# A change to a kernel

A Trainium2 kernel in raw Bass. Each change is traced through the code before it is run; then its result is given, and at the end why.

## The inputs

The reference program's inputs, by name, type and shape:

~~~text
L0_attn_x: float32 [4, 1024, 256]
L0_attn_w_q: float32 [256, 256]
L0_attn_w_k: float32 [256, 64]
L0_attn_w_v: float32 [256, 64]
L0_attn_w_o: float32 [256, 256]
L0_attn_attn_norm_w: float32 [256]
L0_attn_moe_norm_w: float32 [256]
L0_attn_gate_w: float32 [256, 8]
L0_attn_w1: float32 [8, 256, 128]
L0_attn_w3: float32 [8, 256, 128]
L0_attn_w2: float32 [8, 128, 256]
L0_ffn_gate_w: float32 [704, 256]
L0_ffn_up_w: float32 [704, 256]
L0_ffn_down_w: float32 [256, 704]
L0_ffn_gate_s: float32 [704]
L0_ffn_up_s: float32 [704]
L0_ffn_down_s: float32 [256]
~~~

## The kernel

This version passes the check below. Parts that the changes do not touch are left out, as marked.

~~~python
from contextlib import ExitStack
import numpy as np
import concourse.bass as bass
from concourse import mybir
P = 128
F32 = mybir.dt.float32
F32R = mybir.dt.float32r
BF16 = mybir.dt.bfloat16
ALU = mybir.AluOpType
ACT = mybir.ActivationFunctionType
AX_X = mybir.AxisListType.X
B, L, D = 4, 1024, 256
NH, NKV, HD = 16, 4, 16
NE, INTER = 8, 128
# ... lines 15 to 18 left out
TILES = L // P
CH = 512
CHUNKS = L // CH
CT = CH // P
KD = D // P
FM = -(-FI // P)
# ... lines 25 to 29 left out
TERMS = [(0, 0), (0, 1), (1, 0), (1, 1), (0, 2), (2, 0)]
SROWS = len(TERMS) * HD
MROWS = 3
QH = NH // 2
VW = 32
def smax_units(c):
    units = []
    for qt in range(c * CT, (c + 1) * CT):
        for k0 in range(0, (qt + 1) * P, CH):
            kn = min(CH, (qt + 1) * P - k0)
            n = min(GH, CH // kn)
            units += [(qt, list(range(j, j + n)), k0, kn) for j in range(0, GH, n)]
    return units
GROUPS = [(g, c) for c in range(CHUNKS) for g in range(NKV)]
def turn_of(g, c):
    return c * NKV + g
def attention_plan():
# ... lines 47 to 56 left out
    steps = [(g, c, kt) for g, c in GROUPS for kt in range((c + 1) * CT)]
    cost = [(300 + CH - max(0, kt - c * CT) * P) if (g, c, kt) <= LAST_MAX or c == 0 or g < LAST_MAX[0] else 0
            for g, c, kt in steps]
    total, spent = sum(cost), 0
    for (g, c, kt), w in zip(steps, cost):
        before = GROUPS[turn_of(g, c) - 1] if (g, c) != (0, 0) else None
        plan.append(("score", g, c, kt))
        if kt:
# ... lines 65 to 71 stand in the diff
        spent += w
        if (g, c, kt) == LAST_ROW:
            plan.append(last_row)
    plan.append(("value", NKV - 1, CHUNKS - 1, CHUNKS * CT - 1))
    plan.append(("turn", NKV - 1, CHUNKS - 1))
    return plan
LEAD = 41
MROW_BEHIND = 4
LAST_MAX = (NKV - 2, 1, 4)
LAST_ROW = (NKV - 2, 1, 5)
# ... lines 82 to 99 stand in the diff
    (8, "b"): [("stats", 0)], (9, "b"): [("add", 0), ("norm", 0)], (10, "b"): [("stats", 1), ("xt", 0)],
    (11, "b"): [("xt", 1)], (12, "b"): [("norm", 1)], (13, "b"): [("xt", 2)], (14, "a"): [("finish", 0, 0)],
    (14, "b"): [("xt", 3)], (15, "a"): [("finish", 0, 1)],
}
# ... lines 104 to 124 left out
    def __init__(self, sem, per, base=0):
        self.sem, self.per, self.base = sem, per, base
    def at(self, b, k):
        return b * self.per + (k + self.base)
def build(nc, x, w_q, w_k, w_v, w_o, attn_w, moe_w, gate_w, w1, w3, w2,
# ... lines 130 to 136 left out
    N_HALF = NKV * CHUNKS
# ... lines 138 to 145 left out
    with ctx:
        def sb(name, shape, dt):
            return ctx.enter_context(nc.sbuf_tensor(name, shape, dt))
        def sem(name):
            return ctx.enter_context(nc.semaphore(name))
        def count(name, per, base=0):
            return Count(sem(name), per, base)
# ... lines 153 to 155 left out
        wo = pair("wo", [P, KD, D])
        wg1 = pair("wg1", [P, KD, NE, INTER])
        wu3 = pair("wu3", [P, KD, NE, INTER])
        wd2 = pair("wd2", [P, NE, D])
# ... lines 160 to 162 left out
        fdown = pair("fdown", [P, FM, D])
# ... lines 164 to 173 left out
        pick = sb("pick", [P, NE, P], BF16)
        cos_t = sb("cos_t", [P, TILES, HD], F32)
        sin_t = sb("sin_t", [P, TILES, HD], F32)
        ramp = sb("ramp", [P, CT, NE], F32)
        half_neg = sb("half_neg", [P, 8], F32)
        xr = sb("xr", [P, 4, D], F32)
# ... lines 180 to 187 left out
        gsil = sb("gsil", [P, TILES, D], F32)
# ... lines 189 to 192 left out
        mpart = sb("mpart", [P, 2, CT, MROWS, GH], BF16)
        rden = sb("rden", [P, CT, GH], F32)
        mv2 = sb("mv2", [P, 2, CT, 2], F32)
        r2 = sb("r2", [P, 2, CT], F32)
        ptmp2 = sb("ptmp2", [P, 2, CT], F32)
        rt = sb("rt", [P, 8, CT, NE], F32)
        rs = sb("rs", [P, 10, CT], F32)
        cpart = sb("cpart", [P, CT, 3, NE], BF16)
        cT = sb("cT", [P, CHUNKS, CH], BF16)
        mrow = cT[0:GH * MROWS, :, :]
        def shared(*stages):
            made, sizes = [], []
            for stage in stages:
                with ExitStack() as here:
                    got, size = [], 0
                    for name, shape, dt in stage:
                        got.append(here.enter_context(nc.sbuf_tensor(name, shape, dt)))
                        size += int(np.prod(shape[1:])) * (2 if dt == BF16 else 4)
                made.append(got)
# ... lines 212 to 227 stand in the diff
        ((ao, ot), (qk, ra, rb, rr)) = shared(
            [("ao", [P, TILES, D], F32), ("ot", [P, 2, CH], F32)],
            [("qk", [P, 2, QK], F32), ("ra", [P, 2, QK], F32), ("rb", [P, 4, QK], F32),
             ("rr", [P, 3, P], F32)])
        low_row = sgf[0:1, 0, 0:P]
        gsT = gsil[:, :, :].rearrange("p t d -> p (t d)").rearrange("p (k l) -> p k l", k=KD)
        aoT, gu, hd, hmT = [aoT_hi, aoT_lo], [gu_hi, gu_lo], [hd_hi, hd_lo], [hmT_hi, hmT_lo]
        ps_spare = ctx.enter_context(nc.psum_tensor("ps_spare", [P, 2, 512], F32))
        ps_main = ctx.enter_context(nc.psum_tensor("ps_main", [P, 4, 512], F32))
        ps_acc = ctx.enter_context(nc.psum_tensor("ps_acc", [P, 2, 512], F32))
# ... lines 238 to 245 left out
        w_lo_done = sem("w_lo_done")
# ... lines 247 to 258 left out
        ra_done = count("ra_done", TILES)
# ... lines 260 to 272 left out
        flo_done = count("flo_done", CHUNKS * FM)
        fd_ps = count("fd_ps", CHUNKS * FM)
        gsil_done = count("gsil_done", CHUNKS)
        gt_ps = count("gt_ps", 2 * CHUNKS)
        gmul_done = count("gmul_done", 2 * CHUNKS, 1)
# ... lines 278 to 284 stand in the diff
        N_DIAG = NKV * CHUNKS * CT
        tri_done = count("tri_done", 2 * N_DIAG)
        pv_done = count("pv_done", N_STEP)
        ot_done = count("ot_done", N_HALF)
# ... lines 289 to 292 left out
        x1_done = count("x1_done", 2 * CHUNKS)
        st2_done = count("st2_done", CHUNKS)
        r2_done = count("r2_done", CHUNKS)
        hm_done = count("hm_done", CHUNKS)
        hmt_ps = count("hmt_ps", CHUNKS * KD)
        hmhi_done = count("hmhi_done", CHUNKS * KD)
        hmlo_done = count("hmlo_done", CHUNKS * KD)
# ... lines 300 to 307 left out
        N_EX = CHUNKS * NE
# ... lines 309 to 318 left out
        fin_done = count("fin_done", 2 * CHUNKS, 1)
        out_sem = count("out_sem", 16 * 2 * CHUNKS, 1)
# ... lines 321 to 326 left out
        staged = [
# ... lines 328 to 330 left out
            ("fdown", fdown, FM * D, None),
            ("wo", wo, KD * D, None),
            ("wgate", wgate, KD * P, "norm_m"),
            ("wg1", wg1, KD * NE * INTER, "norm_m"),
            ("wu3", wu3, KD * NE * INTER, "norm_m"),
            ("wd2", wd2, NE * D, None),
        ]
        LOADS = {"wqkv": 3, "fgate": 1, "fup": 1, "fdown": 2, "wo": 1, "wgate": 1,
                 "wg1": KD, "wu3": KD, "wd2": 1}
        SLOT_OF = {name: n % SLOTS for n, (name, *_) in enumerate(staged)}
# ... lines 341 to 368 left out
        def gate_bank(c, u):
            return ps_main[:, 2 + u, :] if c else ps_spare[:, 1, :]
        def side(kind, c, n=0):
            if c:
# ... lines 373 to 379 stand in the diff
                eng.wait_ge(consts, 1)
            eng.wait_ge(sem, value)
        block = ctx.enter_context(nc.Block())
        @block.sync
        def _(sp):
# ... lines 385 to 405 left out
            for n, (name, _, cols, _) in enumerate(staged):
                s = stage_w[:, n % SLOTS, 0:cols]
# ... lines 408 to 430 left out
                elif name == "wo":
                    sp.dma_start(s.rearrange("p (k n) -> p k n", k=KD), w_o.rearrange("(k p) n -> p k n", p=P)).then_inc(i, 16)
                elif name == "wgate":
                    sp.wait_ge(consts, 4)
                    sp.dma_start(s.rearrange("p (k n) -> p k n", k=KD)[:, :, 0:NE],
                                 gate_w.rearrange("(k p) n -> p k n", p=P)).then_inc(i, 16)
                elif name in ("wg1", "wu3"):
                    w = w1 if name == "wg1" else w3
                    v = s.rearrange("p (k e n) -> p k e n", k=KD, e=NE)
                    for k in range(KD):
                        sp.dma_start(v[:, k, :, :], w[:, k * P:(k + 1) * P, :].rearrange("e p n -> p e n")).then_inc(i, 16)
                else:
                    sp.dma_start(s.rearrange("p (e n) -> p e n", e=NE), w2.rearrange("e p n -> p e n")).then_inc(i, 16)
            def load_x(b, n, last):
                if n < 4:
                    wait_apart(sp, fin_done.sem, fin_done.at(b, 0))
# ... lines 447 to 449 left out
                else:
                    wait_apart(sp, fin_done.sem, fin_done.at(b, (n - 2 * TILES - 4) // 2 + 1))
# ... lines 452 to 456 left out
            def body(b, last):
                for n in range(4):
                    load_x(b, n, last)
                sp.wait_ge(w_lo_done, len(staged))
                wait_apart(sp, fin_done.sem, fin_done.at(b, 0))
                wait_apart(sp, out_sem.sem, out_sem.at(b, 0))
                for c in range(CHUNKS):
                    wait_apart(sp, parts_out.sem, parts_out.at(b, (c + 1) * CT))
                    for a in range(2):
                        for t, (qp, kp) in enumerate(TERMS):
                            r, x = slice(t * HD, (t + 1) * HD), slice(c * CH, (c + 1) * CH)
                            if a == 0:
                                sp.dma_start(ks[r, :, x], qkT[P - NKV * HD:P, 3 * kp + 2, x])\
                                    .then_inc(stack_in[a][c].sem, 16)
                            sp.dma_start(qs[r, c, a * QH:(a + 1) * QH, :], qkT[:, 3 * qp + a, x])\
                                .then_inc(stack_in[a][c].sem, 16)
                for s in plan:
                    if s[0] == "mrow":
                        _, g, c = s
                        sp.wait_ge(max_used.sem, max_used.at(b, spare[s] + 1))
                        sp.dma_start(qs[SROWS:SROWS + MROWS, c, g * GH:(g + 1) * GH, :],
                                     mrow[:, g % 2, :]).then_inc(mrow_in[g % 2].sem, 16)
                for n in range(4, 2 * TILES + 4):
                    load_x(b, n, last)
                for i in range(0, TILES, 2):
                    wait_apart(sp, fin_done.sem, fin_done.at(b, i // 2 + 1))
                    if i < 4:
                        load_x(b, 2 * TILES + 4 + i, last)
                        load_x(b, 2 * TILES + 5 + i, last)
# ... lines 486 to 494 stand in the diff
            def stage(name, k):
                return stage_w[:, SLOT_OF[name], 0:k * (FIP if k == KD else D)].rearrange("p (k n) -> p k n", k=k)
            for name in ("fgate", "fup"):
                nc.gpsimd.memset(stage(name, KD)[:, :, FI:FIP], 0.0)
# ... lines 499 to 524 left out
            nc.gpsimd.memset(identb[:, :], 0.0).then_inc(out_sem.sem, 1)
            nc.gpsimd.memset(causal[:, :], 0.0).then_inc(fin_done.sem, 1)
# ... lines 527 to 533 left out
            for part in range(3):
                link(nc.gpsimd.affine_select(out=pick[:, :, :], in_=pick[:, :, :], compare_op=ALU.not_equal, fill=1.0,
                                             base=-part * NE, pattern=[[-1, NE], [0, P]], channel_multiplier=1))
            nc.gpsimd.iota(ramp[:, :, :], pattern=[[0, CT], [-1, NE]], base=NE, channel_multiplier=0,
                           allow_small_or_imprecise_dtypes=True).then_inc(consts, 1)
            pool.wait_ge(w_lo_done, SLOT_OF["wgate"] + 1)
            nc.gpsimd.memset(stage_w[:, SLOT_OF["wgate"], 0:KD * P], 0.0).then_inc(consts, 1)
            pool.wait_ge(w_lo_done, len(staged))
            pool.wait_ge(small_in, 16 * 7)
            def body(b):
# ... lines 544 to 548 left out
                def rope(i):
# ... lines 550 to 553 left out
                    for o, s in zip(blocks(ra[:, i % 2, :]), blocks(qk[:, i % 2, :])):
                        last = nc.gpsimd.tensor_tensor(o, s, cos.to_broadcast(list(o.shape)), ALU.mult)
                    last.then_inc(ra_done.sem, 1)
                def pool_side(steps):
                    for kind, *at in steps:
                        if kind == "r2":
# ... lines 560 to 563 left out
                            link(nc.gpsimd.tensor_scalar(ptmp2[:, c, :], ptmp2[:, c, :], EPS, None, ALU.add))
                            nc.gpsimd.tensor_tensor(r2[:, c, :], ptmp2[:, c, :], half_neg[:, 0:CT], ALU.pow)\
                                .then_inc(r2_done.sem, 1)
                        elif kind == "stats":
# ... lines 568 to 586 stand in the diff
                        pool.wait_ge(fd_ps.sem, fd_ps.at(b, j - 1))
                    nc.gpsimd.tensor_tensor(hd_lo[:, j % 2, :], sgf[:, j % 2, :], hd_hi[:, j % 2, :].bitcast(F32),
                                            ALU.subtract).then_inc(flo_done.sem, 1)
                for s in late:
                    pool_side([s])
                    if s[0] == "score" and s[3] >= s[2] * CT:
                        for pr in range(2):
                            n = 2 * order[s] + pr
                            wait_apart(pool, exp_done.sem, exp_done.at(b, n + 1))
                            v = pexp[:, n % 4, :, 0:P]
# ... lines 597 to 599 left out
                for n in range(N_EX):
                    pool_side(BESIDE_EXPERTS.get((n, "a"), []))
                    pool.wait_ge(mhi_done.sem, mhi_done.at(b, n + 1))
                    if n >= 3:
                        pool.wait_ge(md_ps.sem, md_ps.at(b, n - 2))
                    nc.gpsimd.tensor_tensor(gu_lo[:, n % 3, :], sgm[:, n % 2, :], gu_hi[:, n % 3, :].bitcast(F32),
# ... lines 606 to 612 stand in the diff
            def take_norm(b, q, bank):
                c, k = divmod(q, KD)
                act.wait_ge(xt_ps.sem, xt_ps.at(b, q + 1))
                nc.scalar.activation(xnT[0][:, k, c * CH:(c + 1) * CH], ps_spare[:, bank, :], ACT.Copy)\
                    .then_inc(xhi_done.sem, 1)
            def high(n):
                name, halves, cols, _ = staged[n]
                act.wait_ge(w_in[n % SLOTS], landed(name))
                for o, i, factor in split_views(name, halves[0], stage_w[:, n % SLOTS, 0:cols]):
# ... lines 622 to 636 left out
            def body(b):
                def take_qkv(i):
                    act.wait_ge(qkv_ps.sem, qkv_ps.at(b, i + 1))
                    if i >= 2:
                        act.wait_ge(ra_done.sem, ra_done.at(b, i - 1))
# ... lines 642 to 657 left out
                def ffn_tail(c):
                    act.wait_ge(fd_ps.sem, fd_ps.at(b, (c + 1) * FM))
                    if c == 0:
                        wait_apart(act, fin_done.sem, fin_done.at(b, 0))
                    for k in range(KD):
                        last = nc.scalar.activation(gsT[:, k, c * CH:(c + 1) * CH], ps_acc[:, k, :], ACT.Silu,
# ... lines 664 to 668 left out
                for j in range(CHUNKS * FM):
# ... lines 670 to 679 left out
                    if j >= 2:
                        act.wait_ge(flo_done.sem, flo_done.at(b, j - 1))
                    nc.scalar.activation(sgf[:, j % 2, :], ps_main[:, j % 2, :], ACT.Silu, scale=scale_g[:, m:m + 1])\
# ... lines 683 to 690 left out
                    nc.scalar.activation(hd_hi[:, j % 2, :], sgf[:, j % 2, :], ACT.Copy).then_inc(fhi_done.sem, 1)
# ... lines 692 to 695 left out
                def act_side(steps):
                    for kind, *at in steps:
                        if kind == "ao":
# ... lines 699 to 702 left out
                            nc.scalar.activation(aoT[0][:, k, :], side("ao", c, k), ACT.Copy)\
                                .then_inc(aohi_done.sem, 1)
                        elif kind == "hmt":
                            c, k = at
                            act.wait_ge(hmt_ps.sem, hmt_ps.at(b, c * KD + k + 1))
                            nc.scalar.activation(hmT[0][:, k, c * CH:(c + 1) * CH], side("hmt", c, k),
                                                 ACT.Copy).then_inc(hmhi_done.sem, 1)
                        elif kind == "lg":
                            c, = at
                            act.wait_ge(lg_ps.sem, lg_ps.at(b, c + 1))
                            nc.scalar.activation(lgT[:, c, :], side("lg", c)[0:NE, :], ACT.Copy)\
                                .then_inc(lg_out.sem, 1)
                        elif kind == "e":
# ... lines 716 to 718 left out
                        elif kind == "ct_out":
                            c, = at
                            act.wait_ge(ct_ps.sem, ct_ps.at(b, c + 1))
                            nc.scalar.activation(cT[0:3 * NE, c, :],
                                                 side("ct", c)[0:3 * NE, :].bitcast(BF16)[:, 0:CH], ACT.Copy)\
                                .then_inc(ct_done.sem, 1)
                        elif kind == "xt":
                            take_norm(b, at[0], 1)
                for s in late:
                    act_side([s])
                    if s[0] == "score":
                        _, g, c, kt = s
                        q0 = max(0, kt - c * CT) * P
                        w = CH - q0
                        for pr in range(2):
# ... lines 734 to 737 left out
                            nc.scalar.activation(pexp[:, n % 4, :, 0:w], ps_main[:, 2 * pr:2 * pr + 2, 0:w], ACT.Exp,
                                                 scale=SCALE).then_inc(exp_done.sem, 1)
                    if s[0] == "value" and s[3] == (s[2] + 1) * CT - 1:
                        _, g, c, kt = s
                        h = turn_of(g, c)
# ... lines 743 to 745 left out
                        nc.scalar.activation(ot[:, h % 2, :], ps_acc[:, h % 2, :], ACT.Copy).then_inc(ot_done.sem, 1)
                for n in range(N_EX):
# ... lines 748 to 750 left out
                    nc.scalar.activation(sgm[:, n % 2, :], ps_main[:, n % 2, :], ACT.Silu).then_inc(msil_done.sem, 1)
                    act_side(BESIDE_EXPERTS.get((n, "a"), []))
                    act.wait_ge(mh_done.sem, mh_done.at(b, n + 1))
                    if n >= 3:
# ... lines 755 to 761 stand in the diff
            def stats(c, src, got, link):
                for t in range(CT):
                    got(c * CT + t)
                    last = nc.vector.bn_stats(st6[:, t, :], src[:, t, :])
# ... lines 766 to 769 left out
            def normalise(b, c, src=xr):
# ... lines 771 to 773 left out
                for t in range(CT):
                    i = c * CT + t
                    nc.vector.tensor_scalar(xn[:, t, :], src[:, t, :], rstd[:, i:i + 1], nmr[:, i:i + 1],
                                            ALU.mult, ALU.add).then_inc(x_used.sem, 1)
            def norm_low(b, q, bank):
                c, k = divmod(q, KD)
                t = slice(c * CH, (c + 1) * CH)
# ... lines 781 to 788 left out
            def low(n):
                name, halves, cols, _ = staged[n]
                src = stage_w[:, n % SLOTS, 0:cols]
                dve.wait_ge(w_hi_done, n + 1)
                for (o, i, factor), (hi, _, _) in zip(split_views(name, halves[1], src), split_views(name, halves[0], src)):
                    if factor is None:
                        last = nc.vector.tensor_tensor(o, i, hi.bitcast(F32), ALU.subtract)
                    else:
                        last = nc.vector.scalar_tensor_tensor(out=o, in0=i, scalar=factor, in1=hi.bitcast(F32),
# ... lines 798 to 828 left out
            def body(b):
# ... lines 830 to 839 left out
                def rope(i):
# ... lines 841 to 843 left out
                    for n, s in pair:
                        sn = sin_t[:, n, :].rearrange("p (a e two h) -> p a e two h", a=1, two=2, h=1)
                        dve.wait_ge(qkv_out.sem, qkv_out.at(b, n + 1))
                        for dst, src in zip(blocks(rb[:, n % 4, :]), blocks(qk[:, s, :])):
                            dst, src = (v.rearrange("p a (e two) h -> p a e two h", two=2) for v in (dst, src))
                            for o in range(2):
                                d = dst[:, :, :, o, :]
                                last = nc.vector.tensor_tensor(d, src[:, :, :, 1 - o, :],
                                                               sn[:, :, :, o, :].to_broadcast(list(d.shape)), ALU.mult)
                        last.then_inc(rb_done.sem, 1)
                    for n, s in pair:
                        dve.wait_ge(ra_done.sem, ra_done.at(b, n + 1))
# ... lines 856 to 858 left out
                def part_rest(i):
                    dve.wait_ge(phi_done.sem, phi_done.at(b, i + 1))
                    if i:
                        dve.wait_ge(parts_out.sem, parts_out.at(b, i))
                    nc.vector.tensor_tensor(rr[:, :, :], ps_spare[:, 1, 0:3 * P].rearrange("p (a t) -> p a t", a=3),
                                            qkT[:, 0:3, i * P:(i + 1) * P], ALU.subtract).then_inc(pr_done.sem, 1)
# ... lines 865 to 869 left out
                def spare_step(s):
                    if s[0] == "max":
                        _, g, c, u = s
# ... lines 873 to 879 left out
                        if u == len(units[c]) - 1:
# ... lines 881 to 885 left out
                            h = turn_of(g, c)
# ... lines 887 to 894 left out
                    elif s[0] == "mrow":
                        _, g, c = s
                        dve.wait_ge(max_ps.sem, max_ps.at(b, spare[s] + 1))
                        h = turn_of(g, c)
                        if h >= 2:
                            dve.wait_ge(mrow_in[h % 2].sem, mrow_in[h % 2].at(b, 16 * (h // 2)))
                        nc.vector.tensor_copy(mrow[:, g % 2, :],
                                              ps_spare[0:GH * MROWS, bank_of(s), :].bitcast(BF16)[:, 0:CH])\
                            .then_inc(max_used.sem, 1)
                    elif s[0] == "turn":
                        _, g, c = s
                        dve.wait_ge(max_ps.sem, max_ps.at(b, spare[s] + 1))
                        src = ps_spare[:, bank_of(s), :].rearrange("p (t j e) -> p t j e", t=CT, j=GH)
                        if (g, c) != (0, 0):
                            dve.wait_ge(max_used.sem, max_used.at(b, spare[("turn", *GROUPS[turn_of(g, c) - 1])] + 1))
                        link(nc.vector.reciprocal(rden[:, :, :], src[:, :, :, HD]))
                        for t in range(CT):
                            o = ao[:, c * CT + t, g * GH * HD:(g + 1) * GH * HD].rearrange("p (j e) -> p j e", j=GH)
                            last = nc.vector.tensor_tensor(
                                o, src[:, t, :, 0:HD],
                                rden[:, t, :].rearrange("p (j a) -> p j a", a=1).to_broadcast([P, GH, HD]), ALU.mult)
                        last.then_inc(max_used.sem, 1)
# ... lines 917 to 926 stand in the diff
                    dve.wait_ge(fu_ps.sem, fu_ps.at(b, j + 1))
                    dve.wait_ge(fsil_done.sem, fsil_done.at(b, j + 1))
                    nc.vector.scalar_tensor_tensor(out=sgf[:, j % 2, :], in0=ps_main[:, 2 + j % 2, :],
                                                   scalar=scale_u[:, m:m + 1], in1=sgf[:, j % 2, :],
                                                   op0=ALU.mult, op1=ALU.mult).then_inc(fh_done.sem, 1)
                    if 1 <= j <= TILES // 2:
                        part_low(2 * j - 2)
                        part_rest(2 * j - 1)
                    for s in early[j][1]:
                        spare_step(s)
                def wide(v):
                    return v.rearrange("p (t a) -> p t a", a=1).to_broadcast([P, CT, NE])
                def route(c, part):
                    lg = side("lt", c)[:, 0:CT * NE].rearrange("p (t e) -> p t e", e=NE)
                    if part == 0:
# ... lines 942 to 944 left out
                        link(nc.vector.reduce_max(rs[:, 0, :], lg, AX_X))
                        link(nc.vector.tensor_tensor(rt[:, 0], lg, wide(rs[:, 0, :]), ALU.is_equal))
# ... lines 947 to 949 left out
                    elif part == 1:
                        link(nc.vector.scalar_tensor_tensor(out=rt[:, 3].rearrange("p t e -> p (t e)"),
                                                            in0=rt[:, 2].rearrange("p t e -> p (t e)"), scalar=NEG,
                                                            in1=side("lt", c)[:, 0:CT * NE], op0=ALU.mult, op1=ALU.add))
# ... lines 954 to 975 left out
                def add_moe(c):
                    dve.wait_ge(md_ps.sem, md_ps.at(b, (c + 1) * NE))
                    for u in range(2):
                        i = c * CT + 2 * u
                        v = x1[:, i:i + 2, :].rearrange("p t d -> p (t d)")
                        last = nc.vector.tensor_tensor(v, v, ps_acc[:, u, :], ALU.add)
                    last.then_inc(moe_added.sem, 1)
                def finish(c, u):
                    i = c * CT + 2 * u
                    v = x1[:, i:i + 2, :].rearrange("p t d -> p (t d)")
# ... lines 986 to 992 left out
                    nc.vector.tensor_tensor(v, v, xr[:, n % 4:n % 4 + 2, :].rearrange("p t d -> p (t d)"), ALU.add)\
                        .then_inc(fin_done.sem, 1)
                def dve_side(steps):
                    for kind, *at in steps:
                        if kind == "ao_lo":
                            c, k = at
                            dve.wait_ge(aohi_done.sem, aohi_done.at(b, c * KD + k + 1))
# ... lines 1000 to 1016 stand in the diff
                            t = slice(c * CH, (c + 1) * CH)
                            nc.vector.tensor_tensor(hmT[1][:, k, t], side("hmt", c, k),
                                                    hmT[0][:, k, t].bitcast(F32), ALU.subtract)\
                                .then_inc(hmlo_done.sem, 1)
                        elif kind == "route":
                            route(*at)
                        elif kind == "last":
                            spare_step(last_turn)
                        elif kind == "stats":
                            stats(at[0], xr, lambda t: got_x(TILES + t), link)
                        elif kind == "norm":
                            normalise(b, at[0])
                        elif kind == "xt":
                            norm_low(b, at[0], 1)
                        elif kind == "add":
# ... lines 1032 to 1047 stand in the diff
                    if u:
                        link(last, wait_apart)
                        for t in range(CT):
                            last = nc.vector.bn_aggr(mv2[:, c, t, :], st6[:, t, :])
                        last.then_inc(st2_done.sem, 1)
# ... lines 1053 to 1055 left out
                for n in range(N_EX):
# ... lines 1057 to 1060 left out
                    nc.vector.tensor_tensor(sgm[:, s, :], ps_main[:, 2 + s, :], sgm[:, s, :], ALU.mult)\
# ... lines 1062 to 1064 left out
                    nc.vector.tensor_tensor(sgm[:, s, :], ps_spare[:, 0, :], sgm[:, s, :], ALU.mult)\
                        .then_inc(mh_done.sem, 1)
                    dve_side(BESIDE_EXPERTS.get((n, "b"), []))
                add_moe(CHUNKS - 1)
# ... lines 1069 to 1075 stand in the diff
            def three(out_ap, a, bb, a_sel, b_sel, ks, first=True, last=True, without=None):
                passes = {None: ((0, 0), (0, 1), (1, 0)), "a": ((0, 0), (0, 1)), "b": ((0, 0), (1, 0))}[without]
                todo = [(k, x, y) for k in ks for x, y in passes]
                for n, (k, x, y) in enumerate(todo):
# ... lines 1080 to 1082 left out
            def turn_norm(b, q, bank):
                c, k = divmod(q, KD)
                pe.wait_ge(x_used.sem, x_used.at(b, TILES + (c + 1) * CT))
                for t in range(CT):
                    last = nc.tensor.transpose(ps_spare[:, bank, t * P:(t + 1) * P], xn[:, t, k * P:(k + 1) * P],
# ... lines 1088 to 1096 left out
            def body(b, whole):
# ... lines 1098 to 1119 left out
                def spare_step(s):
                    if s[0] == "max":
                        _, g, c, u = s
# ... lines 1123 to 1128 left out
                        for n, j in enumerate(heads):
                            o = ps_spare[:, bank_of(s), n * kn:(n + 1) * kn]
                            diag = k0 + kn == (qt + 1) * P
                            ins = nc.tensor.matmul(o, qs[0:SROWS, c, g * GH + j, (qt - c * CT) * P:(qt - c * CT + 1) * P],
                                                   ks[0:SROWS, g, k0:k0 + kn], start=True, stop=not diag,
# ... lines 1134 to 1138 left out
                    elif s[0] == "mrow":
                        _, g, c = s
                        pe.wait_ge(mpart_done.sem, mpart_done.at(b, turn_of(g, c) + 1))
                        bank_free(s)
                        o = ps_spare[0:GH * MROWS, bank_of(s), :].bitcast(BF16)
# ... lines 1144 to 1147 left out
                    elif s[0] == "turn":
                        _, g, c = s
                        h = turn_of(g, c)
                        pe.wait_ge(ot_done.sem, ot_done.at(b, h + 1))
# ... lines 1152 to 1156 left out
                def pe_side(steps):
                    for kind, *at in steps:
                        if kind == "ao":
# ... lines 1160 to 1165 left out
                            for t in range(CT):
                                ins = nc.tensor.transpose(side("ao", c, k)[:, t * P:(t + 1) * P],
                                                          ao[:, c * CT + t, k * P:(k + 1) * P], ident[:, :])
                            ins.then_inc(aot_ps.sem, 1)
                        elif kind == "wo":
# ... lines 1171 to 1173 left out
                            elif c:
                                pe.wait_ge(x1_done.sem, x1_done.at(b, 2 * c + u))
                            else:
                                pe.wait_ge(ot_done.sem, ot_done.at(b, turn_of(1, 1)))
                            for t in range(2):
                                i = 2 * u + t
                                ins = three(side("wo", c, u)[:, t * D:(t + 1) * D], aoT, wo,
                                            lambda a, k: a[:, k, i * P:(i + 1) * P], lambda a, k: a[:, k, :], range(KD))
                            ins.then_inc(wo_ps.sem, 1)
                        elif kind == "hmt":
# ... lines 1184 to 1191 stand in the diff
                                ins = nc.tensor.transpose(side("hmt", c, k)[:, t * P:(t + 1) * P],
                                                          hm[:, t, k * P:(k + 1) * P], ident[:, :])
                            ins.then_inc(hmt_ps.sem, 1)
                        elif kind == "lg":
                            c, = at
                            pe.wait_ge(hmlo_done.sem, hmlo_done.at(b, (c + 1) * KD))
                            three(side("lg", c), wgate, hmT, lambda a, k: a[:, k, :],
                                  lambda a, k: a[:, k, c * CH:(c + 1) * CH], range(KD)).then_inc(lg_ps.sem, 1)
                        elif kind == "lt":
# ... lines 1201 to 1204 left out
                            for t in range(CT):
                                ins = nc.tensor.transpose(side("lt", c)[:, t * NE:(t + 1) * NE],
                                                          lgT[:, c, t * P:(t + 1) * P], ident[0:NE, 0:NE])
                            ins.then_inc(lt_ps.sem, 1)
                        elif kind == "last":
                            spare_step(last_turn)
                        elif kind == "ct":
                            c, = at
                            pe.wait_ge(cp_done.sem, cp_done.at(b, c + 1))
                            o = side("ct", c)[0:3 * NE, :].bitcast(BF16)
# ... lines 1215 to 1218 left out
                        elif kind == "xt":
# ... lines 1220 to 1227 left out
                        elif kind == "finish":
# ... lines 1229 to 1239 left out
                def down(j, between):
                    c, m = divmod(j, FM)
                    pe.wait_ge(flo_done.sem, flo_done.at(b, j + 1))
# ... lines 1243 to 1247 left out
                    for k in range(KD):
                        for s in between[2 * k:2 * k + 2] if k < KD - 1 else between[2 * k:]:
                            spare_step(s)
                        ins = three(ps_acc[:, k, :], fdown, hd, lambda a, _: a[:, m, k * P:(k + 1) * P],
                                    lambda a, _: a[:, j % 2, :], [0], first=(m == 0), last=(m == FM - 1),
# ... lines 1253 to 1256 left out
                for j in range(CHUNKS * FM):
                    c, m = divmod(j, FM)
                    x_of = lambda t, k: t[:, k, c * CH:(c + 1) * CH]
# ... lines 1260 to 1283 left out
                for s in [m for seg in segments(late) for m in micro_steps(seg)]:
                    if s[0] == "score":
                        _, g, c, kt, pr = s
                        q0 = max(c * CH, kt * P)
# ... lines 1288 to 1294 stand in the diff
                        if n >= 2:
                            pe.wait_ge(exp_done.sem, exp_done.at(b, n - 1))
                        elif n == 0:
                            pe.wait_ge(fh_done.sem, fh_done.at(b, CHUNKS * FM))
                        for j in range(2):
                            ins = nc.tensor.matmul(ps_main[:, 2 * pr + j, 0:w],
                                                   ks[0:SROWS + MROWS, g, kt * P:(kt + 1) * P],
                                                   qs[0:SROWS + MROWS, c, g * GH + 2 * pr + j, CH - w:CH],
                                                   start=True, stop=True)
                        ins.then_inc(st_ps.sem, 1)
                    elif s[0] == "value":
                        _, g, c, kt = s
                        n = order[("score", g, c, kt)]
                        h = turn_of(g, c)
                        q0 = max(0, kt - c * CT) * P
                        if kt >= c * CT:
                            pe.wait_ge(tri_done.sem, tri_done.at(b, 2 * (h * CT + kt - c * CT) + 2))
                        else:
                            pe.wait_ge(exp_done.sem, exp_done.at(b, 2 * n + 2))
                        if kt == 0:
                            if h >= 2:
                                pe.wait_ge(ot_done.sem, ot_done.at(b, h - 1))
# ... lines 1317 to 1323 stand in the diff
                                pe.wait_ge(gsil_done.sem, gsil_done.at(b, CHUNKS))
                        for j in range(GH):
                            ins = nc.tensor.matmul(ps_acc[j * VW:(j + 1) * VW, h % 2, q0:CH], vt[:, kt, g, :],
                                                   pexp[:, (2 * n + j // 2) % 4, j % 2, 0:CH - q0],
                                                   start=(kt == 0), stop=(kt == (c + 1) * CT - 1),
# ... lines 1329 to 1333 left out
                def gate(n):
                    c, e = divmod(n, NE)
# ... lines 1336 to 1340 left out
                    if e == 0:
                        pe.wait_ge(hmlo_done.sem, hmlo_done.at(b, (c + 1) * KD))
                    three(ps_main[:, n % 2, :], wg1, hmT, lambda a, k: a[:, k, e, :],
                          lambda a, k: a[:, k, c * CH:(c + 1) * CH], range(KD)).then_inc(mg_ps.sem, 1)
                def up(n):
                    c, e = divmod(n, NE)
                    if n >= 2:
                        pe.wait_ge(mu_used.sem, mu_used.at(b, n - 1))
                    three(ps_main[:, 2 + n % 2, :], wu3, hmT, lambda a, k: a[:, k, e, :],
                          lambda a, k: a[:, k, c * CH:(c + 1) * CH], range(KD)).then_inc(mu_ps.sem, 1)
                def weights(n):
                    c, e = divmod(n, NE)
# ... lines 1353 to 1358 left out
                def down2(n):
                    c, e = divmod(n, NE)
                    pe.wait_ge(mlo_done.sem, mlo_done.at(b, n + 1))
                    if n == 0:
                        pe.wait_ge(ot_done.sem, ot_done.at(b, N_HALF))
                    elif e == 0:
                        pe.wait_ge(moe_added.sem, moe_added.at(b, c))
                    for t in range(CT):
                        ins = three(ps_acc[:, t // 2, t % 2 * D:(t % 2 + 1) * D], gu, wd2,
                                    lambda a, k: a[:, n % 3, t * P:(t + 1) * P], lambda a, k: a[:, e, :], [0],
                                    first=(e == 0 and t % 2 == 0), last=(e == NE - 1))
                    ins.then_inc(md_ps.sem, 1)
                for n in range(N_EX):
                    if n != NE + 1:
                        gate(n)
                    if n != NE:
                        pe_side(BESIDE_EXPERTS.get((n, "a"), []))
                    up(n)
                    if n != NE:
# ... lines 1378 to 1380 left out
                    if n == NE:
# ... lines 1382 to 1384 left out
                    pe_side(BESIDE_EXPERTS.get((n, "b"), []))
                down2(N_EX - 2)
                pe_side([("finish", CHUNKS - 1, u) for u in range(2)])
                down2(N_EX - 1)
# ... lines 1389 to 1398 stand in the diff
_INS = ['L0_attn_x', 'L0_attn_w_q', 'L0_attn_w_k', 'L0_attn_w_v', 'L0_attn_w_o', 'L0_attn_attn_norm_w',
        'L0_attn_moe_norm_w', 'L0_attn_gate_w', 'L0_attn_w1', 'L0_attn_w3', 'L0_attn_w2', 'L0_ffn_gate_w',
        'L0_ffn_up_w', 'L0_ffn_down_w', 'L0_ffn_gate_s', 'L0_ffn_up_s', 'L0_ffn_down_s']
_TURNED = ('L0_ffn_gate_w', 'L0_ffn_up_w', 'L0_ffn_down_w')
# ... lines 1403 to 1408 left out
def kernel(**inputs):
# ... lines 1410 to 1415 left out
    for name in _INS:
# ... lines 1417 to 1419 left out
        args.append(nc.dram_tensor(f"in_{name}_dram", a.shape, _mybir.dt.from_np(a.dtype), kind="ExternalInput").ap())
    for name, a in zip(("cos", "sin"), rope_tables()):
        arrays[f"in_{name}_dram"] = a
        args.append(nc.dram_tensor(f"in_{name}_dram", a.shape, _mybir.dt.from_np(a.dtype), kind="ExternalInput").ap())
    out = nc.dram_tensor("out_0_dram", (B, L, D), _mybir.dt.float32, kind="ExternalOutput").ap()
# ... lines 1425 to 1427 left out
~~~

## The check

Each version is built for the chip and then run in the instruction-level simulator with its race detector on. The run must end, and the outputs must be finite and agree with the reference within bounds. A version can fail by a data race, a semaphore race, a deadlock, NaN or inf, wrong values, a read of memory that it has not written, or a refusal by the build. The simulator fills memory that was never written with NaN and refuses most reads of bytes that still belong to an earlier tile.

## Change 1, to the kernel above

~~~diff
--- before.py
+++ after.py
@@ -65,7 +65,7 @@
             plan.append(("value", g, c, kt - 1))
         elif before:
             plan.append(("value", *before, (before[1] + 1) * CT - 1))
-        if kt == 1 and before:
+        if kt == 2 and before:
             plan.append(("turn", *before))
         plan += BESIDE_SCORES.get((g, c, kt), [])
         plan += todo[len(todo) * spent // total:len(todo) * (spent + w) // total]
@@ -82,18 +82,20 @@
 SLOTS = 5
 NORM_JOBS = 4
 BESIDE_SCORES = {
-    (0, 1, 2): [("ao", 0, 0)], (0, 1, 3): [("ao_lo", 0, 0)], (0, 1, 4): [("ao", 0, 1)], (0, 1, 5): [("ao_lo", 0, 1)],
-    (0, 1, 6): [("wo", 0, 0)], (0, 1, 7): [("res", 0, 0)],
-    (1, 1, 2): [("wo", 0, 1)], (1, 1, 3): [("res", 0, 1)], (1, 1, 5): [("r2", 0)], (1, 1, 6): [("hm", 0)],
-    (1, 1, 7): [("hmt", 0, 0)],
-    (2, 1, 0): [("hmt_lo", 0, 0)], (2, 1, 2): [("hmt", 0, 1)], (2, 1, 3): [("hmt_lo", 0, 1)], (2, 1, 5): [("lg", 0)],
-    (3, 1, 2): [("lt", 0), ("route", 0, 0)], (3, 1, 3): [("route", 0, 1)], (3, 1, 4): [("e", 0), ("route", 0, 2)],
-    (3, 1, 5): [("route", 0, 3)], (3, 1, 6): [("ct", 0), ("ct_out", 0)],
+    (0, 1, 3): [("ao", 0, 0)], (0, 1, 4): [("ao_lo", 0, 0)], (0, 1, 5): [("ao", 0, 1)], (0, 1, 6): [("ao_lo", 0, 1)],
+    (0, 1, 7): [("wo", 0, 0), ("resx", 0, 0)],
+    (1, 1, 0): [("res", 0, 0)], (1, 1, 1): [("stt", 0, 0)], (1, 1, 3): [("wo", 0, 1), ("resx", 0, 1)],
+    (1, 1, 4): [("res", 0, 1)], (1, 1, 5): [("stt", 0, 1)], (1, 1, 6): [("r2", 0)], (1, 1, 7): [("hm", 0, 0)],
+    (2, 1, 0): [("hm", 0, 1)], (2, 1, 3): [("hmt", 0, 0)], (2, 1, 4): [("hmt_lo", 0, 0)], (2, 1, 5): [("hmt", 0, 1)],
+    (2, 1, 6): [("hmt_lo", 0, 1)], (2, 1, 7): [("lg", 0)],
+    (3, 1, 3): [("lt", 0), ("route", 0, 0)], (3, 1, 4): [("route", 0, 1)], (3, 1, 5): [("e", 0), ("route", 0, 2)],
+    (3, 1, 6): [("route", 0, 3)], (3, 1, 7): [("ct", 0), ("ct_out", 0)],
 }
 BESIDE_EXPERTS = {
     (0, "a"): [("last",)], (0, "b"): [("ao", 1, 0), ("ao_lo", 1, 0)],
-    (1, "b"): [("ao", 1, 1), ("ao_lo", 1, 1)], (2, "a"): [("wo", 1, 0), ("res", 1, 0)],
-    (2, "b"): [("wo", 1, 1), ("res", 1, 1)], (3, "a"): [("r2", 1), ("hm", 1)],
+    (1, "b"): [("ao", 1, 1), ("ao_lo", 1, 1)], (2, "a"): [("wo", 1, 0), ("resx", 1, 0), ("res", 1, 0), ("stt", 1, 0)],
+    (2, "b"): [("wo", 1, 1), ("resx", 1, 1), ("res", 1, 1), ("stt", 1, 1)],
+    (3, "a"): [("r2", 1), ("hm", 1, 0), ("hm", 1, 1)],
     (4, "a"): [("hmt", 1, 0), ("hmt_lo", 1, 0)], (4, "b"): [("hmt", 1, 1), ("hmt_lo", 1, 1)], (5, "b"): [("lg", 1)],
     (6, "a"): [("lt", 1), ("route", 1, 0)], (6, "b"): [("route", 1, 1), ("e", 1)], (7, "a"): [("route", 1, 2)],
     (7, "b"): [("route", 1, 3)], (8, "a"): [("ct", 1), ("ct_out", 1)],
@@ -212,16 +214,16 @@
                 sizes.append(size)
             ctx.enter_context(nc.sbuf_tensor("hold_" + stages[0][0][0], [P, max(sizes)], mybir.dt.uint8))
             return made
-        ((stage_w,), (qs, ks), (aoT_hi, aoT_lo, hm, x1, lgT, sgm, gu_hi, gu_lo)) = shared(
+        ((stage_w,), (qs, ks), (aoT_hi, aoT_lo, hm, x1, lgT, sgm)) = shared(
             [("stage_w", [P, SLOTS, 2048], F32)],
             [("qs", [P, CHUNKS, NH, CH], BF16), ("ks", [P, NKV, L], BF16)],
             [("aoT_hi", [P, KD, CH], F32R), ("aoT_lo", [P, KD, CH], F32R),
-             ("hm", [P, CT, D], F32), ("x1", [P, TILES, D], F32), ("lgT", [NE, CHUNKS, CH], F32), ("sgm", [P, 2, CH], F32),
-             ("gu_hi", [P, 3, CH], F32R), ("gu_lo", [P, 3, CH], F32R)])
-        ((pexp,), (xn, sgf, hd_hi, hd_lo)) = shared(
+             ("hm", [P, CT, D], F32), ("x1", [P, TILES, D], F32), ("lgT", [NE, CHUNKS, CH], F32), ("sgm", [P, 2, CH], F32)])
+        ((pexp,), (xn, sgf, hd_hi, hd_lo), (_, gu_hi, gu_lo)) = shared(
             [("pexp", [P, 4, 2, CH], F32)],
             [("xn", [P, CT, D], F32), ("sgf", [P, 2, CH], F32),
-             ("hd_hi", [P, 2, CH], F32R), ("hd_lo", [P, 2, CH], F32R)])
+             ("hd_hi", [P, 2, CH], F32R), ("hd_lo", [P, 2, CH], F32R)],
+            [("below_gu", [P, CT, D], F32), ("gu_hi", [P, 3, CH], F32R), ("gu_lo", [P, 3, CH], F32R)])
         ((qkT,), (hmT_hi, hmT_lo)) = shared(
             [("qkT", [P, 9, L], BF16)],
             [("hmT_hi", [P, KD, L], F32R), ("hmT_lo", [P, KD, L], F32R)])
@@ -278,7 +280,7 @@
         max_ps = count("max_ps", N_SPARE)
         max_used = count("max_used", N_SPARE)
         mpart_done = count("mpart_done", N_HALF)
-        ones_done = count("ones_done", 1)
+        ones_done = sem("ones_done")
         mrow_in = [count(f"mrow_in{n}", 16 * N_HALF // 2) for n in range(2)]
         st_ps = count("st_ps", 2 * N_STEP)
         exp_done = count("exp_done", 2 * N_STEP)
@@ -373,7 +375,7 @@
                 return ps_spare[:, 1, :]
             if kind in ("lt", "ct"):
                 return ps_spare[:, 0, :]
-            return ps_acc[:, {"ao": 1, "wo": 1 - n, "hmt": n, "lg": 1}[kind], :]
+            return ps_acc[:, {"ao": 1, "wo": 1 - n, "hmt": 1, "lg": 1}[kind], :]
         def wait_apart(eng, sem, value):
             if not isinstance(value, int):
                 value = eng.to_reg(value)
@@ -486,9 +488,8 @@
                     dst = out_v[b, :, i:i + 2, :] if isinstance(b, int) else \
                         out_v[bass.ds(b, 1), :, i:i + 2, :].rearrange("a p t d -> (a p) t d")
                     sp.dma_start(dst, x1[:, i:i + 2, :]).then_inc(out_sem.sem, 16)
-            with sp.Fori(0, B - 1) as b:
-                body(b, False)
-            body(B - 1, True)
+            for b in range(B):
+                body(b, b == B - 1)
             sp.wait_ge(out_sem.sem, out_sem.at(B, 0))
         @block.gpsimd
         def _(pool):
@@ -568,19 +569,17 @@
                             factors(b, at[0], link)
                 def ones_below_k():
                     pool.wait_ge(w_lo_done, len(staged))
-                    pool.wait_ge(fin_done.sem, fin_done.at(b, 0))
-                    wait_apart(pool, out_sem.sem, out_sem.at(b, 0))
-                    wait_apart(pool, flo_done.sem, flo_done.at(b, TILES))
-                    wait_apart(pool, ra_done.sem, ra_done.at(b, TILES))
-                    nc.gpsimd.memset(ks[SROWS:SROWS + MROWS, :, :], 1.0).then_inc(ones_done.sem, 1)
-                    wait_apart(pool, ones_done.sem, ones_done.at(b, 1))
+                    pool.wait_ge(flo_done.sem, flo_done.at(b, TILES))
+                    pool.wait_ge(ra_done.sem, ra_done.at(b, TILES))
+                    nc.gpsimd.memset(ks[SROWS:SROWS + MROWS, :, :], 1.0).then_inc(ones_done, 1)
+                    pool.wait_ge(ones_done, 1)
                 rope(0)
                 rope(1)
                 for j in range(CHUNKS * FM):
                     for i in (2 * j + 2, 2 * j + 3):
                         if i < TILES:
                             rope(i)
-                    if j == TILES:
+                    if b == 0 and j == TILES:
                         ones_below_k()
                     pool.wait_ge(fhi_done.sem, fhi_done.at(b, j + 1))
                     if j >= 2:
@@ -606,7 +605,7 @@
                                             ALU.subtract).then_inc(mlo_done.sem, 1)
                     pool_side(BESIDE_EXPERTS.get((n, "b"), []))
                 assert k[0] == PCHAIN, k[0]
-            with pool.Fori(0, B) as b:
+            for b in range(B):
                 body(b)
         @block.scalar
         def _(act):
@@ -755,7 +754,7 @@
                         act.wait_ge(md_ps.sem, md_ps.at(b, n - 2))
                     nc.scalar.activation(gu_hi[:, n % 3, :], sgm[:, n % 2, :], ACT.Copy).then_inc(mhi_done.sem, 1)
                     act_side(BESIDE_EXPERTS.get((n, "b"), []))
-            with act.Fori(0, B) as b:
+            for b in range(B):
                 body(b)
         @block.vector
         def _(dve):
@@ -917,10 +916,10 @@
                 for j in range(CHUNKS * FM):
                     if 2 <= j <= TILES // 2 + 1:
                         part_low(2 * j - 3)
+                    if 1 <= j <= TILES // 2:
+                        part_rest(2 * j - 2)
                     if 2 * j < TILES:
                         rope(2 * j)
-                    if 1 <= j <= TILES // 2:
-                        part_rest(2 * j - 2)
                     for s in early[j][0]:
                         spare_step(s)
                     m = j % FM
@@ -1000,17 +999,23 @@
                             nc.vector.tensor_tensor(aoT[1][:, k, :], side("ao", c, k),
                                                     aoT[0][:, k, :].bitcast(F32), ALU.subtract)\
                                 .then_inc(aolo_done.sem, 1)
+                        elif kind == "resx":
+                            residual_x(*at)
                         elif kind == "res":
                             residual(*at)
+                        elif kind == "stt":
+                            residual_stats(*at)
                         elif kind == "hm":
-                            c, = at
-                            dve.wait_ge(r2_done.sem, r2_done.at(b, c + 1))
-                            if c:
-                                dve.wait_ge(hmt_ps.sem, hmt_ps.at(b, c * KD))
-                            for t in range(CT):
+                            c, u = at
+                            if u == 0:
+                                dve.wait_ge(r2_done.sem, r2_done.at(b, c + 1))
+                                if c:
+                                    dve.wait_ge(hmt_ps.sem, hmt_ps.at(b, c * KD))
+                            for t in (2 * u, 2 * u + 1):
                                 last = nc.vector.tensor_scalar(hm[:, t, :], x1[:, c * CT + t, :], r2[:, c, t:t + 1],
                                                                None, ALU.mult)
-                            last.then_inc(hm_done.sem, 1)
+                            if u:
+                                last.then_inc(hm_done.sem, 1)
                         elif kind == "hmt_lo":
                             c, k = at
                             dve.wait_ge(hmhi_done.sem, hmhi_done.at(b, c * KD + k + 1))
@@ -1032,16 +1037,20 @@
                             add_moe(at[0])
                         elif kind == "finish":
                             finish(*at)
-                def residual(c, u):
+                def residual_x(c, u):
                     i = c * CT + 2 * u
                     for n in (i, i + 1):
                         got_x(n)
                         nc.vector.tensor_scalar(x1[:, n, :], xr[:, n % 4, :], rstd[:, n:n + 1], nmr[:, n:n + 1],
                                                 ALU.mult, ALU.add).then_inc(x_used.sem, 1)
+                def residual(c, u):
+                    i = c * CT + 2 * u
                     dve.wait_ge(x_used.sem, x_used.at(b, i + 2))
                     dve.wait_ge(wo_ps.sem, wo_ps.at(b, 2 * c + u + 1))
                     v = x1[:, i:i + 2, :].rearrange("p t d -> p (t d)")
                     nc.vector.tensor_tensor(v, v, side("wo", c, u), ALU.add).then_inc(x1_done.sem, 1)
+                def residual_stats(c, u):
+                    i = c * CT + 2 * u
                     dve.wait_ge(x1_done.sem, x1_done.at(b, 2 * c + u + 1))
                     nc.vector.bn_stats(st6[:, 2 * u, :], x1[:, i, :])
                     last = nc.vector.bn_stats(st6[:, 2 * u + 1, :], x1[:, i + 1, :])
@@ -1069,7 +1078,7 @@
                 for u in range(2):
                     finish(CHUNKS - 1, u)
                 assert k[0] == DCHAIN, k[0]
-            with dve.Fori(0, B) as b:
+            for b in range(B):
                 body(b)
         @block.tensor
         def _(pe):
@@ -1184,8 +1193,8 @@
                             c, k = at
                             if k == 0:
                                 pe.wait_ge(hm_done.sem, hm_done.at(b, c + 1))
-                            elif c == 0:
-                                pe.wait_ge(ot_done.sem, ot_done.at(b, turn_of(2, 1)))
+                                if c == 0:
+                                    pe.wait_ge(ot_done.sem, ot_done.at(b, turn_of(2, 1)))
                             else:
                                 pe.wait_ge(hmlo_done.sem, hmlo_done.at(b, c * KD + k))
                             for t in range(CT):
@@ -1288,7 +1297,7 @@
                         w = (c + 1) * CH - q0
                         n = 2 * order[s[:4]] + pr
                         if n == 0:
-                            pe.wait_ge(ones_done.sem, ones_done.at(b, 1))
+                            pe.wait_ge(ones_done, 1)
                         if kt == 0 and pr == 0:
                             h = turn_of(g, c)
                             pe.wait_ge(mrow_in[h % 2].sem, mrow_in[h % 2].at(b, 16 * (h // 2 + 1)))
@@ -1317,7 +1326,7 @@
                             if (g, c) == (1, 1):
                                 pe.wait_ge(x1_done.sem, x1_done.at(b, 1))
                             elif (g, c) == (2, 1):
-                                pe.wait_ge(hmlo_done.sem, hmlo_done.at(b, 1))
+                                pe.wait_ge(x1_done.sem, x1_done.at(b, 2))
                             elif (g, c) == (3, 1):
                                 pe.wait_ge(lg_out.sem, lg_out.at(b, 1))
                             elif h == 0:
@@ -1389,10 +1398,10 @@
             pe.wait_ge(low_flag, 1)
             low_halves = pe.value_load(flag[:, :].bitcast(mybir.dt.int32))
             with pe.If_ne(pe.to_reg(low_halves), 0):
-                with pe.Fori(0, B) as b:
+                for b in range(B):
                     body(b, False)
             with pe.Else():
-                with pe.Fori(0, B) as b:
+                for b in range(B):
                     body(b, True)
 DCHAIN_PER = 78
 PCHAIN_PER = 18
~~~

### Trace

1. Hunks in order.
   - Plan: the `turn` step moves from `kt == 1` to `kt == 2`.
   - `BESIDE_SCORES`, `BESIDE_EXPERTS`: most side jobs in `BESIDE_SCORES` shift by one to four steps; `res` becomes `resx`, `res`, `stt`; `hm` gains a half index.
   - `shared`: `gu_hi`, `gu_lo` leave the `stage_w`/`qs`/`ks` space for the `pexp` space, above `below_gu`.
   - `ones_done`: a plain semaphore; the `ks` ones rows are set in batch 0 only, with two waits gone.
   - `side`: `hmt` of chunk 0 always in `ps_acc` bank 1.
   - All five engines: `Fori` becomes Python `range`.
   - DVE: `part_rest(2 * j - 2)` moves before `rope(2 * j)`.
   - `dve_side`: the split functions.
   - PE: `hmt` wait, `ones_done` wait, wait of value `(2, 1)`.

2. Bytes of the first space. `stage_w` is 5·2048·4 = 40960. `qs` is 2·16·512·2 = 32768 and `ks` 4·1024·2 = 8192, again 40960. The third stage is 4096 (`aoT_hi`) + 4096 (`aoT_lo`) + 4096 (`hm`) + 8192 (`x1`) + 4096 (`lgT`) + 4096 (`sgm`) = 28672. `hold_` stays at 40960. Nothing of the third stage now reaches `ks`, which sits at 32768..40960.

3. Second space. `pexp` is 4·2·512·4 = 16384. The second stage is 4·4096 = 16384. The new one is 4096 + 6144 + 6144 = 16384. The total does not grow, and the tuple `(_, gu_hi, gu_lo)` matches three tensors. `gu` lies at 4096..16384, over `sgf`, `hd_hi`, `hd_lo` and most of `pexp`, but not over `xn` at 0..4096.

4. Is `xn` broken while the experts run? `("norm", 0)` at `(9, "b")` writes `xn` while `gu` slots are live. `below_gu` keeps those 4096 bytes apart, so it is not.

5. Can `gu_hi` of expert 0 overwrite `pexp` still being read? ACT writes it after `mh_done`. Earlier in its own stream, ACT copies `ps_acc` to `ot` for turn 7; its wait is in lines left out, but PE's last values feed that bank and the copy cannot be right without it. PE also reaches expert 0 only after its last value, and the Trainium skill's TensorE page says matmuls start and complete in program order. `mh_done` follows expert-0 matmuls (`ps_main`, `ps_spare`), so all `pexp` reads precede the write. The pool's triangle writes precede those values by `tri_done`. `gu_lo` follows `mhi_done`. Closed.

6. The other way: `sgf` of the next batch against `gu` reads of the last experts. ACT's `Silu` reads `ps_main[:, j % 2, :]`, a product PE issues after `down2(N_EX - 1)` of the previous batch. PE order makes those reads complete first. The pool's read of `gu_hi` is before `mlo_done`, which `down2` awaits. `hd_hi` comes later on ACT, and `hd_lo` after `fhi_done`. Closed.

7. The ones rows. Row 96 starts them: `SROWS` = 6·16 = 96, `MROWS` = 3. Batch 0 at `j == TILES`: `w_lo_done` covers `stage_w` slot 4, whose bytes are exactly `ks`. The removed waits asked in batch 0 for value 1 on `fin_done` and `out_sem`, both given by the pool's opening memsets, so they guarded later batches. In later batches, does anything rewrite rows 96..98 of `ks`? The DMAs use `r` up to row 95, `mrow` goes to `qs`, and step 2 shows no alias except `stage_w`, finished in batch 0. PE waits `ones_done` ≥ 1, set once and never cleared. The rows hold 1.0 for four batches.

8. PSUM banks of chunk 0. Turn `h` accumulates in bank `h % 2`: (0,1) is 4 in bank 0, (1,1) 5 in bank 1, (2,1) 6 in bank 0, (3,1) 7 in bank 1.
   - `wo` 0 uses bank 1 at (0,1,7). Value (1,1,0), issued at step (1,1,1), waits `x1_done` ≥ 1, given by `res` at (1,1,0).
   - `wo` 1 uses bank 0 at (1,1,3) after `ot_done` ≥ 5, so turn 4 is out. Value (2,1,0) waits `x1_done` ≥ 2, given at (1,1,4) after bank 0 was read.
   - `hmt` 0 uses bank 1 at (2,1,3). `turn_of(2, 1)` is 6, so turns 0..5 are copied; turn 5 was the bank's owner. The wait is now on `k == 0`, where bank 1 is first touched.
   - `hmt` 1 reuses bank 1 after `hmlo_done` ≥ 1; `hmlo` itself follows `hmhi_done`, so both readers are through. `lg` waits `hmlo_done` ≥ 2.
   - Value (3,1,0) waits `lg_out` ≥ 1, after ACT read bank 1.
   No two owners overlap.

9. Deadlock through the new order? Chain: `wo` 1 (1,1,3), `res` (1,1,4), `stt` (1,1,5), `r2` (1,1,6), `hm` halves (1,1,7) and (2,1,0), `hmt` (2,1,3), `hmt_lo` (2,1,4), `hmt` 1 (2,1,5), `hmt_lo` 1 (2,1,6), `lg` (2,1,7). Every producer precedes its consumer in the plan. The pool reaches `r2` after exp of (1,1,6), which asks nothing of a later DVE step. The router chain (3,1,3) to (3,1,7) moves as a block. `micro_steps` is left out, so PE's exact interleaving is unseen.

10. `turn` at `kt == 2`: chunk 0 has `kt` 0..3, so it exists for every group. Turn (3,0) comes at (0,1,2), before `ao` at (0,1,3). Turn (2,1) at (3,1,2) precedes `lt` in `ps_spare` bank 0 at (3,1,3). `spare` indices are looked up by step; `bank_free` and the definition of `bank_of` are left out.

11. Split residual. `resx` 0 at (0,1,7) writes `x1` tiles 0 and 1, bytes 12288..14336, which are `qs` chunk 0 heads 12 and 13. DVE has by then waited `aohi_done`, behind PE transposes issued after all chunk 0 scores. `res` waits `x_used` at `i + 2`; `stt` waits `x1_done` at `2 * c + u + 1`; aggregation still follows `link(last, wait_apart)` on the fourth `bn_stats`. Link counts stay, so 78 and 18 still hold if `k` restarts per body (left out). `hm` increments once, after half 1; chunk 1 keeps `hmt_ps` ≥ 2. `x_used` order over tiles 0..7 is unchanged. Other engines have no branch for `resx` or `stt`.

12. `part_rest(0)` before `rope(2)` at `j = 1`: it needs `phi_done` ≥ 1, from tile 0, whose `rope(0)` ran at `j = 0`. Could ACT's high part of tile 0 stand behind something that needs `rope(2)`? The printed `take_qkv` wait is `ra_done` ≥ `i - 1`, satisfied by earlier tiles. The rest of that order is left out. `part_low(2 * j - 3)` still precedes, so `rr` keeps its order.

13. Unrolling. `at(b, k)` gives plain integers with the same values; `wait_apart` then issues one wait, as SP's last batch already did. `dst` handles an integer `b`. The loads of a non-last integer batch are in lines left out.

14. Weighing. The riskiest new access is `gu` over `pexp`, `sgf` and `hd`; `below_gu` and PE's in-order completion behind `mh_done` and the next batch's gate products close it. The bank 1 move is closed by `ot_done` at `turn_of(2, 1)` and `lg_out`. The remaining doubt is a cycle in the unseen orders of steps 9 and 12. The forecast is a pass.

Verdict before the run: it passes the check (chance of passing: 82 in 100).

### Result

The version passed the check. It also gave the right result on a Trainium2 chip.

## Why change 1 passed

A near version failed with a data race:

~~~text
RaceCondition: Serialization hazard (Pool instruction with Q7 core 6 writing SBUF partitions 96-111 then Pool instruction with Q7 core 0 writing SBUF partitions 96-111): the earlier instruction is Pool instruction #65 and engine Pool is only synchronized with Pool instructions through #63 when the current instruction issues; two Q7 cores both reading, or both writing, the same 16 SBUF partitions at the same time can corrupt data and hang the Pool engine (seen on trn2 hardware). Make the Pool engine wait for the earlier instruction's completion before it issues the current one.
Earlier instruction:
[cut]
~~~

From that version to this one:

~~~diff
--- before.py
+++ after.py
@@ -570,5 +570,8 @@
                 def ones_below_k():
                     pool.wait_ge(w_lo_done, len(staged))
+                    pool.wait_ge(flo_done.sem, flo_done.at(b, TILES))
+                    pool.wait_ge(ra_done.sem, ra_done.at(b, TILES))
                     nc.gpsimd.memset(ks[SROWS:SROWS + MROWS, :, :], 1.0).then_inc(ones_done, 1)
+                    pool.wait_ge(ones_done, 1)
                 rope(0)
                 rope(1)
~~~

The most fragile place is `nc.gpsimd.memset(ks[SROWS:SROWS + MROWS, :, :], 1.0)`. `SROWS` is 6·16 = 96, so its rows 96 to 98 belong to Q7 core 0 of that instruction. In an instruction starting at partition 0, core 6 serves 96-111. The message states the rule: two cores writing the same 16 partitions at once can corrupt data and hang Pool. The Trainium skill's GPSIMD page adds that consecutive Pool instructions are no barrier between cores.

The near version lacks the three waits. At `j == TILES` Pool has last passed `fhi_done` for j = 7, which ACT posts after `flo_done.at(b, 6)`; that covers subtractions j = 0 to 5. Subtractions 6 and 7 stay open. This fits "only synchronized with Pool instructions through #63", so #65 is likely the `hd_lo` subtraction of j = 7 and the current instruction the memset.

Here `pool.wait_ge(flo_done.sem, flo_done.at(b, TILES))` demands 8, closing both. The `ra_done` wait covers the ropes. `pool.wait_ge(ones_done, 1)` holds the next full-width subtraction behind the memset; dropping it alone is not run. The kernel before the change had these three as `wait_apart`; this one keeps them in plain form. The chip run is also right.

The trace in hindsight. Step 7 decided the memset's aliases and later batches, but its question was only who rewrites rows 96 to 98; it never tested Pool's own neighbours, where the near version broke, and never mentioned the kept `flo_done`, `ra_done` and Pool `ones_done` waits. The forecast therefore stood with that risk unexamined.

Step 5 rested partly on left-out waits before the `ot` copy, steps 9 and 12 on left-out `micro_steps` and ACT order, step 10 on `bank_free` and `bank_of`, step 11 on the restart of `k`, step 13 on unseen loads. The passing run settles the deadlock doubts of steps 9 and 12 for the simulator, and the chip run completed with the right result.

To carry over. When a Pool instruction starting at a nonzero partition such as 96 sits between full-width Pool instructions, check that Pool waits for the completion of its predecessors before it, and for its own before the next. Map cores from each operand's start partition, even where the buffers differ.
